# A change to a kernel

A Trainium2 kernel in raw Bass. Each change is traced through the code before it is run; then its result is given, and at the end why.

## The inputs

From the reference program:

~~~python
kernel_name = 'mk_gnn_resnorm_d4_gnn_r64_590b6a'
~~~

The reference program's inputs, by name, type and shape:

~~~text
x: float32 [50000, 256]
src: int32 [25000]
dst: int32 [25000]
edge_type_16: int32 [25000]
edge_type_24: int32 [25000]
edge_weight: float32 [25000]
L0_gnn_W: float32 [256, 512]
L0_gnn_gamma: float32 [256]
L0_gnn_beta: float32 [256]
L1_gnn_W1: float32 [16, 64, 4, 4]
L1_gnn_root1: float32 [256, 256]
L1_gnn_bias1: float32 [256]
L1_gnn_W2: float32 [16, 64, 4, 4]
L1_gnn_root2: float32 [256, 256]
L1_gnn_bias2: float32 [256]
L2_gnn_relation_emb: float32 [24, 256]
L2_gnn_fc_w: float32 [256, 512]
L2_gnn_fc_b: float32 [256]
L3_gnn_W1: float32 [256, 256]
L3_gnn_b1: float32 [256]
L3_gnn_W2: float32 [256, 256]
L3_gnn_b2: float32 [256]
~~~

## The kernel

This version passes the check below. Parts that the changes do not touch are left out, as marked.

~~~python
from contextlib import ExitStack
import numpy as np
import concourse.bass as bass
from concourse import mybir
F32 = mybir.dt.float32
BF16 = mybir.dt.bfloat16
F16 = mybir.dt.float16
I32 = mybir.dt.int32
ALU = mybir.AluOpType
ACT = mybir.ActivationFunctionType
AX = mybir.AxisListType
P = 128
# ... lines 13 to 16 left out
HOP, OCT = 16, 8
# ... lines 18 to 24 left out
ROW = D + 2 * R2
# ... lines 26 to 95 left out
def move_tiles(sp, graph, s, tiles, source, result, target, later=(), lead=0):
# ... lines 97 to 119 left out
    with sp.Fori(0, groups) as g:
        rows = rows_of("store", STORE, g * RING)
        next_rows = {n: rows_of(n, LOAD, (g + 1) * RING + n) for n in leads}
        for k in range(RING):
# ... lines 124 to 129 left out
            sp.dma_start(target[bass.ds(rows[k], P), :], result[:, k, :]).then_inc(s["stored"][k], 16)
# ... lines 131 to 197 left out
class Scatter:
    LISTS = 20
    def __init__(self, pool, sems, target, place, source):
        self.pool, self.sems, self.target, self.place, self.source, self.sent = pool, sems, target, place, source, 0
    def send(self, column):
        part = self.sent // self.LISTS
        if part >= 2 and self.sent % self.LISTS == 0:
            self.pool.wait_ge(self.sems[part % 2], part // 2 * self.LISTS * 16)
        self.pool.indirect_dma_start(self.target, bass.IndirectOffsetOnAxis(ap=self.place[:, column:column + 1], axis=0),
                                     self.source(column), None).then_inc(self.sems[part % 2], 16)
# ... lines 208 to 227 left out
        self.before = sb("before", [P, P], BF16)
        self.not_before = sb("not_before", [P, P], BF16)
def make_constants(nc, c):
    with Phase(nc, "const") as ph:
        made, numbered, spared = ph.sem("made"), ph.sem("numbered"), ph.sem("spared")
        with nc.Block() as block:
# ... lines 234 to 240 left out
            def _(pool):
# ... lines 242 to 253 left out
                for t in (c.ident, c.ident_b):
                    chain.step(pool.affine_select(out=t[:], in_=t[:], compare_op=ALU.not_equal, fill=1.0, base=0,
                                                  pattern=[[-1, P]], channel_multiplier=1))
                chain.step(pool.affine_select(out=c.before[:], in_=c.before[:], compare_op=ALU.is_ge, fill=1.0,
                                              base=0, pattern=[[-1, P]], channel_multiplier=1))
                chain.step(pool.affine_select(out=c.not_before[:], in_=c.not_before[:], compare_op=ALU.is_ge,
                                              fill=0.0, base=0, pattern=[[-1, P]], channel_multiplier=1))
# ... lines 261 to 563 left out
def run_pairs(eng, graph, steps):
    groups = load_groups(eng, graph)
    for n in range(-max(ahead for _, ahead in steps), 0):
        for step, ahead in steps:
            if n + ahead >= 0:
                step(Pair(0, n + ahead))
    with eng.Fori(0, groups) as g:
        for n in range(PAIRS):
            for step, ahead in steps:
                step(Pair(g, n + ahead))
def run_wide_pairs(eng, graph, steps):
    hops = load_hops(eng, graph)
    for n in range(-max(ahead for _, ahead in steps), 0):
        for step, ahead in steps:
            if n + ahead >= 0:
                step(WidePair(0, n + ahead))
    with eng.Fori(0, hops) as g:
        for n in range(RING):
            for step, ahead in steps:
                step(WidePair(g, n + ahead))
class Norm:
# ... lines 585 to 592 left out
    def centre(self, dve, pair):
        dve.tensor_scalar(self.minus_mean[:, pair.both], self.sum[:, pair.both], -1.0 / D, None, ALU.mult)\
            .then_inc(self.centred, 1)
    def square(self, act, pair, values):
        pair.wait(act, self.centred)
        for q, (j, k) in enumerate(pair.each()):
            if self.junk_slots == 4 and q >= 4:
                act.wait_ge(self.squared, j - 3)
            act.activation(self.junk[:, k % self.junk_slots, :], values[:, k, :], ACT.Square, bias=self.minus_mean[:, k:k + 1],
                           accum_out=self.squares[:, k:k + 1]).then_inc(self.squared, 1)
    def spread(self, act, pair, values):
        self.square(act, pair, values)
# ... lines 605 to 610 left out
    def shift(self, dve, pair):
# ... lines 612 to 614 left out
    def apply(self, act, s, pair, result, values, scale=None, done=None):
        pass_wait(act, s, self.shifted, pair.number + 1)
        for _, k in pair.each():
            act.wait_ge(s["stored"][k], (pair.lap + 1) * 16)
            act.activation(result[:, k, 0:D], values[:, k, :], ACT.Identity,
                           scale=(self.scale if scale is None else scale)[:, k:k + 1], bias=self.bias[:, k:k + 1])\
                .then_inc(s["out_ready"] if done is None else done, 1)
def mean_layer(nc, c, graph, w, gamma, beta, eps, x_in, x_both, x_out, relations, edges, records, rel_source, landing):
    with Phase(nc, "l0") as ph:
        gathered = landing.slots(RING)
        agg_t, products, scaled, shifted, summed, result = (
            ph.sb(k, [P, RING, D], F32) for k in ("agg_t", "products", "scaled", "shifted", "summed", "result"))
# ... lines 627 to 638 left out
        with nc.Block() as block:
            @block.sync
            def _(sp):
# ... lines 642 to 654 left out
                with sp.Fori(0, hops) as g:
                    for half in range(2):
# ... lines 657 to 659 left out
                        for k in range(RING):
# ... lines 661 to 663 left out
                            sp.dma_start(x_out[bass.ds(rows[k], P), :], result[:, k, :]).then_inc(s["stored"][k], 16)
# ... lines 665 to 686 left out
            def _(dve):
# ... lines 688 to 699 left out
                def centre_inner(pair):
                    pair.wait_items(dve, s["products"])
                    inner.centre(dve, pair)
# ... lines 703 to 716 left out
                def centre_outer(pair):
                    pair.wait_items(dve, s["summed"])
                    outer.centre(dve, pair)
# ... lines 720 to 725 left out
                run_wide_pairs(dve, graph, ((lambda p: inner.invert(dve, p), 1), (centre_inner, 2), (combine, 1),
                                       (lambda p: outer.invert(dve, p), 0), (lambda p: outer.shift(dve, p), 0),
                                       (accumulate, 5), (centre_outer, 1)))
            @block.scalar
            def _(act):
# ... lines 731 to 735 left out
                run_wide_pairs(act, graph, ((lambda p: outer.spread(act, p, summed), 0),
                                       (lambda p: inner.spread(act, p, products), 2), (take, 3),
                                       (lambda p: outer.apply(act, s, p, result, summed), 0)))
# ... lines 739 to 760 left out
def count_edges_and_message(nc, c, graphs, all_node_rows, relations, records, rel_source, name, blocks, x_in, messages, landing):
# ... lines 762 to 768 left out
    with Phase(nc, name) as ph:
# ... lines 770 to 792 left out
        with nc.Block() as block:
# ... lines 794 to 942 left out
            def _(pe):
# ... lines 944 to 974 left out
                def look_up(g, h):
# ... lines 976 to 994 left out
                for pair in range(PAIRS_ALL):
# ... lines 996 to 1000 left out
                    elif SCANNED <= pair < LOOKED:
                        look_up(pair - SCANNED, (pair - SCANNED) % 2)
# ... lines 1003 to 1009 left out
                with pe.Fori(COUNTED // 2, (groups + 1) // 2) as both:
                    for h in range(2):
                        look_up(both * 2 + h, h)
# ... lines 1013 to 1111 left out
def relation_layer(nc, c, graph, name, root, bias, eps, x_in, messages, x_out, landing, residual=None, project=None):
    with Phase(nc, name) as ph:
# ... lines 1114 to 1116 left out
        result = ph.sb("result", [P, RING, D if project is None else ROW], F32)
# ... lines 1118 to 1133 left out
        norm = Norm(ph, "norm", eps) if residual is not None else None
        both_bias = bias[:].unsqueeze(1).broadcast_to([P, 2, D])
        with nc.Block() as block:
            @block.sync
            def _(sp):
                later = () if residual is None else ((res, residual, s["in_res"], s["res_done"], 4 + 2 * r),)
                move_tiles(sp, graph, s, x, x_in, result, x_out, later, lead=4 + 2 * r)
# ... lines 1141 to 1144 left out
            def _(dve):
# ... lines 1146 to 1148 left out
                def add_up(pair, q):
# ... lines 1150 to 1166 left out
                def add_residual(pair):
                    pass_wait(dve, s, s["res_done"], pair.item + 2)
                    for j, k in pair.each():
                        dve.wait_ge(s["total"], j + 2)
                        dve.scalar_tensor_tensor(summed[:, k, :], total[:, k, :], 1.0, biased[:, k, :], ALU.mult, ALU.add,
                                                 accum_out=norm.sum[:, k:k + 1]).then_inc(s["summed"], 1)
                def centre(pair):
                    pair.wait_items(dve, s["summed"])
                    norm.centre(dve, pair)
                def finish(pair):
                    pair.wait(dve, s["projected"])
                    dve.tensor_copy(result[:, pair.both, D:], ps_p[pair.slot // 2 % 2]).then_inc(s["out_ready"], 2)
# ... lines 1179 to 1183 left out
                if residual is None:
                    steps = [(lambda p: add_up(p, 0), 1), (make_hot, 3), (lambda p: add_up(p, 1), 1), (add_bias, 0)]
                else:
                    steps = [(lambda p: add_up(p, 0), r + 1), (add_bias, r + 2), (lambda p: add_up(p, 1), r + 1), (make_hot, r + 3),
                             (lambda p: norm.invert(dve, p), r), (add_residual, r + 1), (lambda p: norm.shift(dve, p), r),
                             (centre, r + 1)] + ([(finish, 0)] if project is not None else [])
                run_pairs(dve, graph, steps)
            @block.scalar
            def _(act):
# ... lines 1193 to 1197 left out
                def relu(pair):
                    pass_wait(act, s, s["biased"], pair.number + 1)
                    for j, k in pair.each():
                        act.wait_ge(s["stored"][k], (pair.lap + 1) * 16)
                        act.activation(result[:, k, :], biased[:, k, :], ACT.Relu).then_inc(s["out_ready"], 1)
# ... lines 1203 to 1208 left out
                else:
# ... lines 1210 to 1212 left out
                    steps = [(lambda p: norm.spread(act, p, summed), r), (evacuate, r + 4)]
                    steps += [(evacuate_y, 1)] if project is not None else []
                    run_pairs(act, graph, steps + [(lambda p: norm.apply(act, s, p, result, summed, done=applied), r)])
            @block.tensor
            def _(pe):
# ... lines 1218 to 1237 left out
                def turn_y(pair):
                    pe.wait_ge(s["yt"], pair.number + 1)
                    pair.wait_items(pe, s["applied"])
                    for j, k in pair.each():
                        for f in range(2):
                            last = pe.transpose(ps_y[k // 2 % 2][:, k % 2, f * P:(f + 1) * P],
                                                result[:, k, f * P:(f + 1) * P], c.ident[:])
# ... lines 1245 to 1254 left out
def interaction_layer(nc, c, graph, w1, w2, bias, eps, x_in, x_out, landing):
    with Phase(nc, "l3") as ph:
        gathered = landing.slots(RING)
        x, agg_t, x_t, mix_t, biased, leaky, summed, result = (
            ph.sb(k, [P, RING, D], F32) for k in ("x", "agg_t", "x_t", "mix_t", "biased", "leaky", "summed",
                                                  "result"))
# ... lines 1261 to 1272 left out
        norm = Norm(ph, "norm", eps)
        with nc.Block() as block:
            @block.sync
            def _(sp):
                move_tiles(sp, graph, s, x, x_in, result, x_out, lead=2)
# ... lines 1278 to 1281 left out
            def _(dve):
# ... lines 1283 to 1308 left out
                def guard(pair):
# ... lines 1310 to 1315 left out
                def add(pair):
                    pair.wait(dve, s["inverted"])
                    for j, k in pair.each():
                        dve.scalar_tensor_tensor(summed[:, k, :], leaky[:, k, :], inverse[:, k:k + 1], x[:, k, :],
                                                 ALU.mult, ALU.add, accum_out=norm.sum[:, k:k + 1]).then_inc(s["summed"], 1)
                def centre(pair):
                    pair.wait_items(dve, s["summed"])
                    norm.centre(dve, pair)
# ... lines 1324 to 1327 left out
                run_pairs(dve, graph, ((guard, 1), (mix, 3), (invert, 1), (activate, 2), (add, 1),
                                       (lambda p: norm.invert(dve, p), 0), (lambda p: norm.shift(dve, p), 0),
                                       (accumulate, 5), (centre, 1)))
            @block.scalar
            def _(act):
# ... lines 1333 to 1336 left out
                def measure(pair):
                    for j, k in pair.each():
                        act.wait_ge(s["leaky"], j + 1)
                        act.activation(squares[:, k % 2, :], leaky[:, k, :], ACT.Square, accum_out=square_sum[:, k:k + 1])\
                            .then_inc(s["squared"], 1)
                    pair.wait_items(act, s["squared"])
                    act.activation(length[:, pair.both], square_sum[:, pair.both], ACT.Sqrt).then_inc(s["rooted"], 1)
                run_pairs(act, graph, ((lambda p: norm.spread(act, p, summed), 0), (measure, 2), (evacuate, 4),
                                       (lambda p: norm.apply(act, s, p, result, summed), 0)))
# ... lines 1346 to 1377 left out
class InverseRoot:
# ... lines 1379 to 1383 left out
    def guess(self, act, shift, pair):
        pair.wait(act, self.have_v)
        act.activation(self.log[:, pair.both], self.v[:, pair.both], ACT.Ln, scale=float(2 ** LN_SCALE)).then_inc(self.logged, 1)
        pair.wait(act, self.logged)
        act.activation(self.y[:, pair.both], self.log[:, pair.both], ACT.Exp, scale=-0.5, bias=shift[:])\
            .then_inc(self.first, 1)
    def square(self, dve, pair):
        pair.wait(dve, self.first)
        dve.tensor_tensor(self.a[:, pair.both], self.y[:, pair.both], self.y[:, pair.both], ALU.mult).then_inc(self.s_a, 1)
    def weigh(self, dve, pair):
        pair.wait(dve, self.s_a)
        dve.scalar_tensor_tensor(self.b[:, pair.both], self.a[:, pair.both], -0.5, self.v[:, pair.both], ALU.mult, ALU.mult)\
            .then_inc(self.s_b, 1)
    def improve(self, dve, pair):
        pair.wait(dve, self.s_b)
        dve.scalar_tensor_tensor(self.root[:, pair.both], self.b[:, pair.both], 1.5, self.y[:, pair.both], ALU.add, ALU.mult)\
            .then_inc(self.done, 1)
# ... lines 1401 to 1419 left out
def run_octets(eng, graph, steps):
    hops = load_hops(eng, graph)
    for n in range(-max(ahead for _, ahead in steps), 0):
        for step, ahead in steps:
            if n + ahead >= 0:
                step(Octet(0, n + ahead))
    with eng.Fori(0, hops) as g:
        for n in range(2):
            for step, ahead in steps:
                step(Octet(g, n + ahead))
def part(step, n):
    return lambda o: step(o, n)
OWN_FIRST, OWN_LAST = 0, OCT
def attention_hop(nc, c, graph, name, node_rows, w, x_in, x_out, landing, residual=None):
    last_hop = residual is not None
    width = D if last_hop else ROW
    own_pe = OWN_LAST if last_hop else OWN_FIRST
    own_dve = OCT - own_pe
    with Phase(nc, name) as ph:
# ... lines 1439 to 1448 left out
        result = ph.sb("result", [P, HOP, width], F32)
# ... lines 1450 to 1456 left out
        diag = ph.sb("diag", [P, OCT, P], F32) if own_pe else None
# ... lines 1458 to 1501 left out
        inv = InverseRoot(ph, "inv")
        if last_hop:
            norm, inv2 = Norm(ph, "norm", None, HOP), InverseRoot(ph, "inv2")
        with nc.Block() as block:
            @block.sync
            def _(sp):
# ... lines 1508 to 1522 left out
                def load_x(octet):
                    tiles = tiles_of("x", octet, x_in)
                    if octet.after(2):
                        if own_pe:
                            sp.wait_ge(s["agg_done"], octet.item - OCT)
                            sp.sem_inc(s["passed"], 1)
                        if own_dve:
                            sp.wait_ge(s["mixed"], (octet.number - 1) * own_dve)
# ... lines 1531 to 1544 left out
                def store(octet):
                    rows = rows_of("store", STORE, octet)
                    for q in range(OCT):
                        k = octet.base + q
                        sp.wait_ge(s["out_ready"], octet.item + (q + 2))
                        sp.dma_start(x_out[bass.ds(rows[q], P), :], result[:, k, :]).then_inc(s["stored"][k], 16)
# ... lines 1551 to 1587 left out
            def _(pool):
# ... lines 1589 to 1617 left out
                def diagonals(octet):
# ... lines 1619 to 1628 left out
                    pool.tensor_tensor(diag[:, 0:own_pe, :], c.ident[:].unsqueeze(1).broadcast_to([P, own_pe, P]),
                                       guarded[:, octet.half, 0:own_pe].unsqueeze(2).broadcast_to([P, own_pe, P]), ALU.mult)\
# ... lines 1631 to 1633 left out
                for n in range(2 * fixed + 3):
                    gather_fixed(Octet(0, n))
                    if own_pe and n > 0:
                        diagonals(Octet(0, n - 1))
                pool.sem_inc(s["index_copied"], 2 * (2 * fixed + 3))
                with pool.Fori(fixed, hops) as g:
                    for n in range(2):
                        gather(Octet(g, n + 3))
                        if own_pe:
# ... lines 1643 to 1647 left out
            def _(dve):
                dve_regs = [dve.alloc_register(f"{name}_dve_slot_{k}") for k in range(OCT)]
                def find_slots(o):
                    load_slots(dve, dve_regs, o)
                def find_nodes(o):
# ... lines 1653 to 1664 left out
                def scores(o):
# ... lines 1666 to 1677 left out
                def guard(o):
# ... lines 1679 to 1684 left out
                def add_self(o, h):
                    at = slots_of(dve, dve_regs)
                    first, end = halves[h]
                    if first <= own_pe:
                        pass_wait(dve, s, s["guarded"], o.number + 1)
                        pass_wait(dve, s, in_x[o.half], (o.lap + 1) * 16)
                    if h == 0:
                        wait_reuse(o)
                    for j, k in o.each()[max(first, own_pe):end]:
                        q = k % OCT
                        dve.wait_ge(s["agg_done"], o.item + bank_end(q))
                        dve.scalar_tensor_tensor(like_sums(q, z[:, k, :]),
                                                 like_sums(q, x[:, bass.ds(at[q] + o.base, 1), :].rearrange("p k d -> p (k d)")),
                                                 guarded[:, o.half, q:q + 1], sums(q), ALU.mult, ALU.add).then_inc(s["mixed"], 1)
                def add_up(o, h):
                    first, end = halves[h]
                    if h == 0:
                        pass_wait(dve, s, s["shrunk"], o.number + 1)
                        if own_pe:
                            wait_reuse(o)
                    if end > own_pe:
                        pass_wait(dve, s, s["mixed"], o.number * own_dve + end - own_pe)
                    for j, k in o.each()[first:end]:
                        q = k % OCT
                        if q < own_pe and (q == first or bank_end(q - 1) != bank_end(q)):
                            pass_wait(dve, s, s["agg_done"], o.item + bank_end(q))
                        dve.wait_ge(s["added"], j + 1)
                        if q < own_pe:
                            dve.scalar_tensor_tensor(like_sums(q, z[:, k, :]), like_sums(q, z[:, (k - 1) % HOP, :]),
                                                     shrink[:, o.half, q:q + 1], sums(q), ALU.mult, ALU.add).then_inc(s["added"], 1)
                        else:
                            dve.scalar_tensor_tensor(z[:, k, :], z[:, (k - 1) % HOP, :], shrink[:, o.half, q:q + 1], z[:, k, :],
                                                     ALU.mult, ALU.add).then_inc(s["added"], 1)
                def maximum(o):
                    o.wait(dve, s["e_done"])
                    dve.tensor_reduce(peak[:], ps_e[:], AX.X, ALU.max).then_inc(s["peak"], 1)
                    if o.after(1):
                        pass_wait(dve, s, s["wrapped"] if o.half == 0 else s["top"], o.lap if o.half == 0 else o.number)
                    o.wait(dve, s["peak"])
                    dve.tensor_tensor_scan(top[:, o.base + 1:o.base + 1 + OCT], restart[:, bass.ds(o.item, OCT)], peak[:],
                                           top[:, o.base:o.base + 1], ALU.add, ALU.max).then_inc(s["top"], 1)
                    o.wait(dve, s["top"])
                    dve.tensor_tensor(old_top[:], top[:, o.both], restart[:, bass.ds(o.item, OCT)], ALU.add)\
                        .then_inc(s["old_top"], 1)
                    dve.tensor_scalar(below[:, o.half, :], top[:, o.base + 1:o.base + 1 + OCT], -1.0, -FLOOR, ALU.mult, ALU.min)\
                        .then_inc(s["below"], 1)
                    dve.tensor_scalar(empty[:, o.half, :], top[:, o.base + 1:o.base + 1 + OCT], FLOOR, None, ALU.is_le)\
                        .then_inc(s["empty"], 1)
                    o.wait(dve, s["old_top"])
                    dve.tensor_tensor(minus[:, o.half, :], old_top[:], top[:, o.base + 1:o.base + 1 + OCT], ALU.subtract)\
                        .then_inc(s["minus"], 1)
                    if o.half == 1:
                        dve.tensor_copy(top[:, 0:1], top[:, HOP:HOP + 1]).then_inc(s["wrapped"], 1)
                def have_square(o):
                    o.wait_items(dve, s["squared"])
                    dve.tensor_scalar(inv.v[:, o.both], total_sq[:, o.both], TINY, None, ALU.max).then_inc(inv.have_v, 1)
                def add_residual(o):
                    at = slots_of(dve, dve_regs)
                    pass_wait(dve, s, inv.done, o.number + 1)
                    pass_wait(dve, s, in_res[o.half], (o.lap + 1) * 16)
                    for j, k in o.each():
                        dve.wait_ge(s["stored"][k], (o.lap + 1) * 16)
                        dve.scalar_tensor_tensor(result[:, k, :], z[:, k, :], inv.root[:, k:k + 1], res[:, bass.ds(at[k % OCT], 1), :],
                                                 ALU.mult, ALU.add, accum_out=norm.sum[:, k:k + 1]).then_inc(s["summed"], 1)
                def centre(o):
                    o.wait_items(dve, s["summed"])
                    norm.centre(dve, o)
                def have_variance(o):
                    o.wait_items(dve, norm.squared)
                    dve.tensor_scalar(inv2.v[:, o.both], norm.squares[:, o.both], 1.0 / D, EPS, ALU.mult, ALU.add)\
                        .then_inc(inv2.have_v, 1)
                def shift_bias(o):
                    o.wait(dve, inv2.done)
                    dve.tensor_tensor(norm.bias[:, o.both], norm.minus_mean[:, o.both], inv2.root[:, o.both],
                                      ALU.mult).then_inc(norm.shifted, 1)
                for buffer in (z[:, HOP - 1, :], top[:]):
                    dve.memset(buffer, 0.0)
                dve.drain().then_inc(s["zeroed"], 1)
                dve.tensor_scalar(restart[:], graph.keep[:], -2 * MASK, 2 * MASK, ALU.mult, ALU.add).then_inc(s["zeroed"], 1)
                dve.wait_ge(s["zeroed"], 2)
                dve.sem_inc(s["added"], 1)
# ... lines 1766 to 1779 stand in the diff
                def measure(o, first, n):
                    for j, k in o.each()[first:first + n]:
                        act.wait_ge(s["added"], j + 2)
                        act.activation(squares[:, k % OCT, :], z[:, k, 0:D], ACT.Square, accum_out=total_sq[:, k:k + 1])\
                            .then_inc(s["squared"], 1)
                def decay(o):
                    o.wait(act, s["minus"])
                    act.activation(shrink[:, o.half, :], minus[:, o.half, :], ACT.Exp).then_inc(s["shrunk"], 1)
                def chances(o, h):
                    if h == 0:
                        pass_wait(act, s, s["below"], o.number + 1)
                    if o.after(1):
                        act.wait_ge(s["p_turned"], o.number * 2 + (h - 1))
                    for j, k in o.each()[h * 4:h * 4 + 4]:
                        act.activation(chance[:, k % OCT, :], ps_e[:, k % OCT, :], ACT.Exp,
                                       bias=below[:, o.half, k % OCT:k % OCT + 1], accum_out=share[:, k:k + 1])\
                            .then_inc(s["chance"], 1)
                def take_chances(o, h):
                    act.wait_ge(s["p_turned"], o.number * 2 + (h + 1))
                    if o.after(1):
                        pass_wait(act, s, s["agg_done"], o.item + (h * 4 + 4 - OCT))
                    act.copy(hot[:, h * 4:h * 4 + 4, :], ps_e[:, h * 4:h * 4 + 4, :]).then_inc(s["made"], 1)
                def scale_rows(o, h):
                    pass_wait(act, s, inv.done, o.number + 1)
                    for j, k in o.each()[h * 4:h * 4 + 4]:
                        act.wait_ge(s["stored"][k], (o.lap + 1) * 16)
                        act.activation(result[:, k, :], z[:, k, :], ACT.Copy, scale=inv.root[:, k:k + 1])\
                            .then_inc(s["out_ready"], 1)
                def apply(o):
                    pass_wait(act, s, norm.shifted, o.number + 1)
                    for j, k in o.each():
                        act.activation(result[:, k, :], result[:, k, :], ACT.Identity, scale=inv2.root[:, k:k + 1],
                                       bias=norm.bias[:, k:k + 1]).then_inc(s["out_ready"], 1)
# ... lines 1813 to 1825 stand in the diff
                pe_regs = [pe.alloc_register(f"{name}_pe_slot_{k}") for k in range(OCT)]
                own_regs = [pe.alloc_register(f"{name}_pe_own_{k}") for k in range(OCT)]
                def find_slots(o):
                    load_slots(pe, pe_regs, o)
                def find_own(o):
                    load_slots(pe, own_regs, o)
                def wait_sums(o, q):
                    if o.after(1):
                        if q < own_pe:
                            pe.wait_ge(s["added"], o.item + (bank_end(q) + 1 - OCT))
                        else:
                            pe.wait_ge(s["mixed"], (o.number - 1) * own_dve + (bank_end(q) - own_pe))
                def own_rows(o, n):
                    at = slots_of(pe, own_regs)
                    if n == 0:
                        o.wait(pe, s["diag"])
                        pe.wait_ge(in_x[o.half], (o.lap + 1) * 16)
                        pe.sem_inc(s["passed"], 1)
                    for j, k in o.each()[2 * n:min(2 * n + 2, own_pe)]:
                        q = k % OCT
                        wait_sums(o, q)
                        for out, cols in parts_of(q):
                            pe.matmul(out, diag[:, q, :], x[:, bass.ds(at[q] + o.base, 1), cols].rearrange("p k d -> p (k d)"),
                                      start=opens(q), stop=False)
                def aggregate(o, n):
                    if n % 2 == 0:
                        pe.wait_ge(s["made"], o.number * 2 + (n // 2 + 1))
                        pe.wait_ge(in_g[o.half * 2 + n // 2], (o.lap + 1) * 64)
                        pe.sem_inc(s["passed"], 1)
                    for j, k in o.each()[2 * n:2 * n + 2]:
                        q = k % OCT
                        if q >= own_pe:
                            wait_sums(o, q)
                        for out, cols in parts_of(q):
                            last = pe.matmul(out, hot[:, q, :], gathered[:, k, cols], start=(q >= own_pe), stop=(q >= own_pe or closes(q)))
                        last.then_inc(s["agg_done"], 1)
                def spread(o):
                    o.wait(pe, s["score"])
                    o.wait(pe, s["masked"])
                    for h in range(2):
                        first = o.base + h * 4
                        if o.after(1):
                            pe.wait_ge(s["made"], o.number * 2 + (h - 1))
                        pe.matmul(ps_e[:, h * 4:h * 4 + 4, :], c.ident_b[:], mask[:, first:first + 4, :], start=True, stop=False)
                        for q in range(4):
                            last = pe.matmul(ps_e[:, h * 4 + q, :], score[:, first + q:first + q + 1].broadcast_to([P, P]),
                                             c.ident[:], start=False, stop=(q == 3))
                    last.then_inc(s["e_done"], 1)
                def turn_chances(o, h):
                    pe.wait_ge(s["chance"], o.item + h * 4 + 4)
                    for q in range(4):
                        last = pe.transpose(ps_e[:, h * 4 + q, :], chance[:, h * 4 + q, :], c.ident[:])
                    last.then_inc(s["p_turned"], 1)
                def look_up(o):
                    o.wait(pe, s["hot"])
                    pe.wait_ge(in_head[o.half], (o.lap + 1) * 16)
                    if o.after(1):
                        pe.wait_ge(s["both"], o.number)
                    if not last_hop and o.after(2):
                        pe.wait_ge(s["mixed"], (o.number - 1) * own_dve)
                    at = slots_of(pe, pe_regs)
                    pe.matmul(ps_s[:, 0:OCT * R2], c.ident[:], w.heads_bias[:].rearrange("p k r -> p (k r)"), start=True, stop=False)
                    for j, k in o.each():
                        last = pe.matmul(ps_a[:, k % OCT, :], hot_t[:, k, :],
                                         head[:, bass.ds(at[k % OCT] + o.base, 1), :].rearrange("p k r -> p (k r)"),
                                         start=False, stop=(k % OCT == OCT - 1))
                    last.then_inc(s["looked"], 1)
                def fill(o, n):
                    keep_busy(pe, c, ps_spare, n)
                def fill_early(o, n):
                    if o.after(1):
                        pe.wait_ge(s["mixed"], (o.number - 1) * own_dve + (7 - own_pe))
                    keep_busy(pe, c, ps_g[:, 4, 0:TILES + 1], n)
                def fill_late(o, n):
                    if own_pe:
                        pe.wait_ge(s["added"], o.item + 4)
                    else:
# ... lines 1903 to 1919 stand in the diff
        self.heads = sb("heads_w", [P, 2, 2 * R2], F32)
        self.heads_bias = sb("heads_bias", [P, OCT, R2], F32)
        self.l3 = [sb(f"l3_w{k}", [P, 2, D], F32) for k in range(2)]
        self.l3_bias = sb("l3_bias", [P, D], F32)
        self.eps = sb("eps", [P, 1], F32)
        self.shift = sb("shift", [P, 1], F32)
    def hold_first(self, sb):
        self.l0 = sb("l0_w", [P, 4, D], F32)
        self.gamma, self.beta = sb("gamma", [P, D], F32), sb("beta", [P, D], F32)
        self.root = [sb(f"root{k}", [P, 2, D], F32) for k in range(2)]
        self.bias = [sb(f"l1_bias{k}", [P, D], F32) for k in range(2)]
class WeightParts:
    def __init__(self, sb):
        self.fc = sb("fc", [P, 2, 2 * D + 1], F32)
        self.rel = sb("rel", [P, 2, R2], F32)
        self.bias2 = sb("bias2", [P, D], F32)
def load_weights(nc, sp, s_weights, w, parts, a):
    halves = "(b p) o -> p b o"
    loads = ((w.l0[:], a["L0_gnn_W"].rearrange(halves, p=P)),
             (w.root[0][:], a["L1_gnn_root1"].rearrange(halves, p=P)),
             (w.root[1][:], a["L1_gnn_root2"].rearrange(halves, p=P)),
             (w.l3[0][:], a["L3_gnn_W1"].rearrange(halves, p=P)),
             (w.l3[1][:], a["L3_gnn_W2"].rearrange(halves, p=P)),
             (parts.fc[:, :, 0:2 * D], a["L2_gnn_fc_w"].rearrange(halves, p=P)),
             (parts.rel[:], a["L2_gnn_relation_emb"].rearrange(halves, p=P)),
             (w.gamma[:], a["L0_gnn_gamma"].partition_broadcast(P)),
             (w.beta[:], a["L0_gnn_beta"].partition_broadcast(P)),
             (w.bias[0][:], a["L1_gnn_bias1"].partition_broadcast(P)),
             (w.bias[1][:], a["L1_gnn_bias2"].partition_broadcast(P)),
             (w.l3_bias[:], a["L3_gnn_b1"].partition_broadcast(P)),
             (parts.bias2[:], a["L3_gnn_b2"].partition_broadcast(P)))
    for dst, src in loads:
        sp.dma_start(dst, src).then_inc(s_weights, 16)
    with nc.allow_non_contiguous_dma(reason="256 values once"):
        sp.dma_start(parts.fc[:, :, 2 * D:], a["L2_gnn_fc_b"].rearrange("(b p o) -> p b o", p=P, o=1)).then_inc(s_weights, 16)
    return len(loads) + 1
def combine_weights(nc, c, w, parts, graph, records):
    with Phase(nc, "weights") as ph:
        ps_h = ph.ps("h", [P, 2 * D])
        ps_t = ph.ps("t", [P, 2 * D])
        s_in, s_v, s_fc = ph.sem("in"), ph.sem("v"), ph.sem("fc")
        fc, rel = parts.fc, parts.rel
        with nc.Block() as block:
            @block.sync
            def _(sp):
                sp.dma_start(graph.meta[:], records.rearrange("(p i) f -> p i f", p=P)).then_inc(s_in, 16)
                sp.wait_ge(s_in, 16)
            @block.vector
            def _(dve):
                chain = Chain(dve, s_v)
                dve.memset(w.eps[:], EPS)
                dve.memset(w.shift[:], float(np.log(2.0) * LN_SCALE / 2))
                chain.step(dve.tensor_tensor(w.l3_bias[:], w.l3_bias[:], parts.bias2[:], ALU.add))
                dve.wait_ge(s_fc, 1)
                chain.step(dve.tensor_copy(w.heads[:].rearrange("p f r -> p (f r)"), ps_h[:, 0:4 * R2]))
                chain.step(dve.tensor_copy(w.heads_bias[:], ps_t[:, 0:R2].unsqueeze(1).broadcast_to([P, OCT, R2])))
            @block.tensor
            def _(pe):
                for f in range(2):
                    for side in range(2):
                        out = ps_h[:, (f * 2 + side) * R2:(f * 2 + side + 1) * R2]
                        first = (1 - side) * D + f * P
                        for b in range(2):
                            pe.matmul(out, fc[:, b, first:first + P], rel[:, b, :], start=(b == 0), stop=(b == 1))
                for b in range(2):
                    last = pe.matmul(ps_t[:, 0:R2], fc[:, b, 2 * D:].broadcast_to([P, P]), rel[:, b, :], start=(b == 0), stop=(b == 1))
                last.then_inc(s_fc, 1)
def build(nc, a, out):
    def dram(name, shape, dt=F32):
        return nc.dram_tensor(name, shape, dt).ap()
    with ExitStack() as ctx:
        def sb(name, shape, dt):
            return ctx.enter_context(nc.sbuf_tensor(name, shape, dt))
        c, w = Constants(sb), Weights(sb)
        graphs = [Graph(sb, "by_src", False), Graph(sb, "by_dst", True)]
        by_src, by_dst = graphs
        item_records = [dram(f"item_records{o}", (P * ITEMS, FIELDS)) for o in range(2)]
        rel_source = dram("rel_source_rows", (MESSAGES, 1), I32)
        messages = dram("messages", (MESSAGES, D))
        item_rows = [(dram(f"rows_i{o}", (3, ITEMS), I32), dram(f"rows_f{o}", (ITEMS,))) for o in range(2)]
# ... lines 2000 to 2002 left out
        with ExitStack() as first:
            def sb_first(name, shape, dt):
                return first.enter_context(nc.sbuf_tensor(name, shape, dt))
# ... lines 2006 to 2056 left out
~~~

## The check

Each version is built for the chip and then run in the instruction-level simulator with its race detector on. The run must end, and the outputs must be finite and agree with the reference within bounds. A version can fail by a data race, a semaphore race, a deadlock, NaN or inf, wrong values, a read of memory that it has not written, or a refusal by the build. The simulator fills memory that was never written with NaN and refuses most reads of bytes that still belong to an earlier tile. The race detector takes semaphore waits and drains, with what follows from them, as order. Queue order serves between TensorE's matmuls and transposes, except in the row-tile case below; on another engine it does not order a compute instruction's write after an earlier compute instruction's read, whatever the distance. It also counts as data races, when nothing orders them, two engines on one PSUM bank and 32-partition quadrant, reads included; two matmuls from different row tiles of one tiling mode into one bank and quadrant; and two Pool instructions in which different Q7 cores both read or both write the same 16 partitions, the cores being counted from each operand's start partition. A wait on an engine's compute instruction covers its earlier compute instructions. Most reads of SBUF or PSUM bytes last written under another tensor's name are refused, padding included.

## Change 1, to the kernel above

~~~diff
--- before.py
+++ after.py
@@ -1766,14 +1766,13 @@
                 dve.sem_inc(s["out_ready"], 1)
                 square, weigh, improve = (lambda o: inv.square(dve, o)), (lambda o: inv.weigh(dve, o)), (lambda o: inv.improve(dve, o))
                 if last_hop:
-                    steps = [(add_residual, 0), (find_slots, 1), (centre, 0), (scores, 2), (part(add_up, 0), 1), (have_variance, 0), (maximum, 2)]
-                    steps += [(part(add_self, 1), 1)] if own_dve else []
-                    steps += [(part(add_up, 1), 1), (find_nodes, 3), (have_square, 1), (lambda o: inv2.square(dve, o), 0),
-                             (lambda o: inv2.weigh(dve, o), 0), (lambda o: inv2.improve(dve, o), 0), (square, 1),
-                             (weigh, 1), (shift_bias, 0), (improve, 1)]
+                    steps = [(add_residual, 0), (centre, 0), (scores, 2), (part(add_up, 0), 1), (maximum, 2), (find_slots, 1),
+                             (part(add_up, 1), 1), (find_nodes, 3), (have_variance, 0), (have_square, 1), (lambda o: inv2.square(dve, o), 0),
+                             (lambda o: inv2.weigh(dve, o), 0), (lambda o: inv2.improve(dve, o), 0), (shift_bias, 0), (square, 1),
+                             (weigh, 1), (improve, 1)]
                 else:
-                    steps = [(scores, 2), (square, 0), (weigh, 0), (improve, 0), (guard, 1), (part(add_self, 0), 1), (part(add_up, 0), 1),
-                             (maximum, 2), (part(add_self, 1), 1), (part(add_up, 1), 1), (find_nodes, 3), (find_slots, 2), (have_square, 1)]
+                    steps = [(part(add_self, 1), 1), (find_nodes, 3), (part(add_up, 0), 1), (part(add_up, 1), 1), (scores, 3), (find_slots, 2),
+                             (guard, 2), (part(add_self, 0), 2), (have_square, 1), (maximum, 3), (square, 1), (weigh, 1), (improve, 1)]
                 run_octets(dve, graph, steps)
             @block.scalar
             def _(act):
@@ -1813,13 +1812,13 @@
                 act.preload_act_table_set("natural_log_exp_and_others")
                 act.wait_ge(s["zeroed"], 2)
                 if last_hop:
-                    steps = [(lambda o: norm.square(act, o, result), 0), (lambda o: measure(o, 0, 4), 1), (lambda o: inv2.guess(act, w.shift, o), 0),
-                             (part(chances, 0), 2), (part(chances, 1), 2), (lambda o: measure(o, 4, 4), 1), (decay, 2),
-                             (lambda o: inv.guess(act, w.shift, o), 1), (part(take_chances, 0), 2), (part(take_chances, 1), 2), (apply, 0)]
+                    steps = [(lambda o: measure(o, 0, 4), 1), (part(chances, 0), 2), (part(chances, 1), 2), (lambda o: measure(o, 4, 4), 1),
+                             (lambda o: inv2.guess(act, w.shift, o), 0), (lambda o: inv.guess(act, w.shift, o), 1), (decay, 2),
+                             (part(take_chances, 0), 2), (apply, 0), (part(take_chances, 1), 2), (lambda o: norm.square(act, o, result), 1)]
                 else:
-                    steps = [(part(scale_rows, 0), 0), (part(scale_rows, 1), 0), (lambda o: measure(o, 0, 3), 1), (part(chances, 0), 2),
-                             (part(chances, 1), 2), (decay, 2), (part(take_chances, 0), 2), (lambda o: measure(o, 3, 5), 1),
-                             (part(take_chances, 1), 2), (lambda o: inv.guess(act, w.shift, o), 1)]
+                    steps = [(decay, 2), (part(scale_rows, 0), 0), (part(scale_rows, 1), 0), (part(take_chances, 1), 2),
+                             (lambda o: measure(o, 0, 3), 1), (lambda o: measure(o, 3, 5), 1), (lambda o: inv.guess(act, w.shift, o), 1),
+                             (part(chances, 0), 3), (part(chances, 1), 3), (part(take_chances, 0), 3)]
                 run_octets(act, graph, steps)
             @block.tensor
             def _(pe):
@@ -1903,17 +1902,14 @@
                         pe.wait_ge(s["mixed"], o.item + 3)
                     keep_busy(pe, c, ps_g[:, 0, 0:TILES + 1], n)
                 if last_hop:
-                    steps = [(find_slots, 3), (find_own, 1), (part(own_rows, 0), 1), (part(aggregate, 0), 1), (part(own_rows, 1), 1)]
-                    steps += [(part(own_rows, 2), 1), (part(aggregate, 1), 1), (part(aggregate, 2), 1), (part(own_rows, 3), 1)] if not own_dve else [
-                              (part(aggregate, 1), 1), (part(aggregate, 2), 1)]
-                    steps += [(spread, 2), (part(aggregate, 3), 1), (part(fill, 8), 2), (part(turn_chances, 0), 2),
-                             (part(turn_chances, 1), 2), (look_up, 3)]
+                    steps = [(find_slots, 3), (find_own, 1), (part(own_rows, 0), 1), (part(own_rows, 1), 1), (part(own_rows, 2), 1),
+                             (part(aggregate, 0), 1), (part(aggregate, 1), 1), (part(own_rows, 3), 1), (spread, 2), (part(aggregate, 2), 1),
+                             (part(aggregate, 3), 1), (part(fill, 4), 2), (part(turn_chances, 0), 2), (look_up, 3), (part(turn_chances, 1), 2)]
                 else:
                     steps = [(find_slots, 3)]
-                    steps += [(find_own, 1), (part(own_rows, 0), 1), (part(own_rows, 1), 1)] if own_pe else []
-                    steps += [(part(aggregate, 0), 1), (part(aggregate, 1), 1), (part(fill_early, 4), 1), (spread, 2),
-                             (part(aggregate, 2), 1), (part(aggregate, 3), 1), (part(fill_late, 20), 1), (part(turn_chances, 0), 2),
-                             (part(fill_late, 4), 1), (part(turn_chances, 1), 2), (look_up, 3), (part(fill_late, 6), 1)]
+                    steps += [(part(aggregate, 0), 2), (part(aggregate, 1), 2), (look_up, 3), (part(aggregate, 2), 2), (spread, 3),
+                             (part(aggregate, 3), 2), (part(fill_late, 8), 2), (part(turn_chances, 0), 3), (part(fill_late, 4), 2),
+                             (part(turn_chances, 1), 3), (part(fill_late, 4), 2)]
                 run_octets(pe, graph, steps)
 class Weights:
     def __init__(self, sb):
~~~

### Trace

1. Diff, hunk by hunk.
 - DVE, last hop: `have_variance` moves later, `find_slots` goes behind `maximum`, `add_self` disappears and `shift_bias` moves. `centre` and `add_residual` stay at ahead 0.
 - DVE, other hops: `scores` and `maximum` go from 2 to 3, `guard` and `add_self` half 0 from 1 to 2, and the `inv` steps from 0 to 1. Touches `guarded`, `z`, `shrink`, `minus`, `below`, `empty`.
 - ACT, last hop: `norm.square` goes from first at ahead 0 to last at ahead 1; `apply` sits between the two `take_chances`. Touches `norm.centred`, `norm.squared`.
 - ACT, other hops: `decay` first; `chances` and `take_chances` half 0 at 3.
 - PE, last hop: `own_rows` 0 to 2 come before `aggregate`, the fill drops to 4, and `look_up` sits between the two turns.
 - PE, other hops: aggregates at 2, `spread` and turns at 3, `fill_early` gone, own-row steps dropped.

2. `run_octets` by hand. The prologue runs n from -max to -1 wherever `n + ahead >= 0`. The loop then runs n = 0 to N-1 with N = 2·hops. A step of ahead a therefore runs for octets 0 to N-1+a, so N+a times. No trimming exists at the end. Every wait must have a producer whose ahead is at least as large as the waiter's.

3. Other hops (`own_pe` = 0, `own_dve` = 8), is the PE order live? In iteration n, `aggregate(n+2, 0)` waits `made >= 2(n+2)+1`, from `take_chances(n+2, 0)`, last on ACT in iteration n-1. `aggregate(n+2, 2)` needs `2(n+2)+2`, from `take_chances(n+2, 1)` in ACT iteration n. That step needs `p_turned` from PE iteration n-1 and `agg_done >= 8(n+2)`, all of octet n+1, also iteration n-1. `spread(n+3)` needs the same two `made` values. No cycle appears.

4. Does `look_up(n+3)` block? It waits `mixed >= (n+2)*8`, the whole of octet n+1. The last of these is `add_self(n+1, 1)`, now first on DVE in iteration n, and its `agg_done` comes from PE iteration n-1. For octet 2 at n = -1 the value is 8, given by octet 0's halves at n = -2 and -1. Closed.

5. Are the DVE registers right? `find_slots(n+2)` precedes `add_self(n+2, 0)` in iteration n, and `add_self(n+2, 1)` uses the same registers first in iteration n+1. In the last hop, `add_residual(n)` reads registers filled by `find_slots(n)` in iteration n-1, with octet 0's filled at n = -1.

6. Half buffers in the other hops. `maximum(n+3)` overwrites `minus` and `below` of octet n+1. The reader of `minus`, `decay(n+1)`, is covered by `pass_wait(dve, s, s["shrunk"], o.number + 1)` in `add_up(n+1, 0)`, earlier in iteration n; that ACT completion also covers the older `chances(n+1)`, the reader of `below`. `decay(n+2)` overwrites `shrink` of octet n after waiting on `minus` of octet n+2, which lies behind `add_up(n)` on DVE. `guard(n+2)` overwrites `guarded` of octet n after `add_up(n, 1)` waited for every `mixed` of that octet.

7. `z` reuse: `add_self(n+2, 0)` writes the slots that `scale_rows(n)` reads on ACT. The call `wait_reuse(o)` stands before the write, but its body is left out. ACT reaches `scale_rows(n)` from `decay(n+2)` (DVE iteration n-1) and `improve(n)` (iteration n-1), so such a wait could be met. `fill_late(n+2)` still waits `mixed >= o.item + 3` for the matching octet before writing `ps_g` bank 0. Removing `fill_early` removes only its own wait with it.

8. Aheads in the other hops: `measure` 1 against `add_up` 1; `guess` 1 against `have_square` 1; `scale_rows` 0 against `improve` 1; `decay` 2 against `maximum` 3; `take_chances` at most 3 against turns 3. Every printed consumer is covered at the tail. The deeper `in_x` and `masked` waits, and the width of `restart`, depend on left-out lines and stay open.

9. Last hop, PE. `own_rows(0..2)` before `aggregate(0)` needs `diag`, `in_x` and earlier `added`, none of which depends on this octet's aggregates. Turn 0 waits on `chance`, which ACT produces before `inv2.guess(n)`. `look_up(n+3)` waits on `hot`, which follows `find_nodes(n+3)` on DVE after `add_up(n+1, 1)`; its aggregates stand earlier in PE's list. No steady cycle appears.

10. Last hop, ACT: `norm.square` at ahead 1. `square` begins with `pair.wait(act, self.centred)`, and `centred` rises once per `centre`, which is `(centre, 0)`. At n = -1 ACT waits for octet 0. DVE reaches `add_residual(0)` and `centre(0)` in iteration 0, and `inv.done` for octet 0 came at n = -1, so that passes. A middle end of iteration n waits for octet n+1, centred early in DVE iteration n+1; `improve(n+1)` already ran in iteration n from a `guess(n+1)` issued before the wait. The steady loop moves.

11. The tail of the same pair. At n = N-1 ACT issues `norm.square` for octet N, whose wait needs the centring of octet N, that is N+1 increments. `centre` at ahead 0 runs only for octets 0 to N-1 and gives N. With hops = 2, N = 4: ACT asks for 5 and the last value is 4. The printed code increments `centred` nowhere else, and DVE finishes after `improve(N)`. ACT never passes, so the block never ends. In the old list both had ahead 0 and the counts agreed.

12. Other last-hop pairs: `have_variance` 0 is covered by `square` 1; `inv2.guess` 0 matches `have_variance` 0; `apply` 0 matches `shift_bias` 0; `measure` and `inv.guess` 1 match `add_up` and `have_square` 1. Only `norm.square` waits for a count that its producer never reaches.

13. Weighing: the unmet `centred` wait is met on every schedule at the end of the last hop. No race follows from the printed lines before it, and the earlier hops' open points rest on unseen lines. The forecast is a hang, with ACT waiting for the centring of an octet that DVE never centres.

Verdict before the run: it deadlocks (chance of passing: 4 in 100).

### Result

The version deadlocked.

~~~text
DeadlockException: Deadlock detected!
simulate(): machine quiescent with 18 timeline(s) still parked — deadlock:
  The program has branches, so an instruction said to be still to come may never run.
  Core 0: ACT is stuck at I-27244 (Activation, kernel.py:601): l2b_norm_centred (Sem247) is 50 and must be >= 51. Everything found on this core that adds to it has run; DVE I-26839 (TensorScalarPtr, kernel.py:594) is the last in program order.
  Core 0: PL is stuck at I-28366 (EventSemaphore, just before kernel.py:84): bar
~~~

## Trying a fix

Step 11 found it: `l2b_norm_centred` stops at 50, octet N's `norm.square` wants 51, and line 594 is `centre`. The repair must match `centre`'s ahead 0 yet keep the squares before `inv2.guess`; heading ACT's list does both without extra residual work.

~~~diff
--- before.py
+++ after.py
@@ -1813,7 +1813,8 @@
                 act.wait_ge(s["zeroed"], 2)
                 if last_hop:
-                    steps = [(lambda o: measure(o, 0, 4), 1), (part(chances, 0), 2), (part(chances, 1), 2), (lambda o: measure(o, 4, 4), 1),
+                    steps = [(lambda o: norm.square(act, o, result), 0),
+                             (lambda o: measure(o, 0, 4), 1), (part(chances, 0), 2), (part(chances, 1), 2), (lambda o: measure(o, 4, 4), 1),
                              (lambda o: inv2.guess(act, w.shift, o), 0), (lambda o: inv.guess(act, w.shift, o), 1), (decay, 2),
-                             (part(take_chances, 0), 2), (apply, 0), (part(take_chances, 1), 2), (lambda o: norm.square(act, o, result), 1)]
+                             (part(take_chances, 0), 2), (apply, 0), (part(take_chances, 1), 2)]
                 else:
                     steps = [(decay, 2), (part(scale_rows, 0), 0), (part(scale_rows, 1), 0), (part(take_chances, 1), 2),
~~~

Last place at ahead 1 and first place at ahead 0 give the same ACT order for every octet below N, and only the unmatched octet N disappears. `have_variance(n)` still gets its squares before `inv2.guess(n)` waits for it. No count or buffer changes. The remaining risk is a race, or wrong values in the final layer, that the deadlock hid; the earlier hops had already run past their own waits, so a pass is likely. Chance of passing: 88 in 100.

The patched version passed the check.

The run confirms the forecast for the simulator; the patched version was not run on a chip. The patch cures the fault: only octet N's squares are given up. In the cause, "must match `centre`'s ahead 0" is too strong: raising `add_residual` and `centre` to 1 together, and moving both behind `improve`, whose `inv.done` `add_residual` waits for, would also balance this count, at the cost of a residual octet whose loads rest on left-out lines. The printed lists show no other place to mend.

## Why change 1 failed

At every octet for which a step runs, the last included, the count it waits for must be one that the steps incrementing that semaphore reach. The rule follows from the loop arithmetic of `run_octets`, which trims no tail, and the first run confirms it. Before the change, equal aheads of 0 protected `norm.square`.

A chip would hang too (not run): the Trainium skill's page on debugging hangs gives an unsatisfiable set of semaphore waits as a usual kernel-level cause.

The trace in hindsight. The forecast before the first run was right. Steps 10 and 11 decided it, and they hold: the 5 against 4 with hops = 2 was an illustration, and the run shows the same difference of one.

Among others rechecked, step 4 holds: `look_up(n+3)` waits for (n+2)*8 `mixed`, and the value for octet 2 is 8.

The last sentence of step 2 is too strict. In the other hops `look_up` at ahead 3 waits on `mixed`, which `add_self` raises at aheads 2 and 1, and the patched version passes: `look_up` asks only for `(o.number - 1) * own_dve`, a count that lags its own octet.

The order of reuse of `z` in step 7, and the deeper `in_x` and `masked` waits and the width of `restart` in step 8, rest on left-out lines. The patched version keeps those parts of the change, so its run settles them for the simulator.

To carry over. When a step's ahead count changes in a software-pipelined list whose loop does not trim the tail, compare the count it waits for at its last octet with the total that the producers of that semaphore reach. A waiter that needs its own octet's count and runs ahead of its producer can move through the steady loop and hang at the tail; one that needs only an earlier octet's count may run ahead by that lag.
